# A change to a kernel

A Trainium2 kernel in Tile for eight cores. Each change is traced through the code before it is run; then its result is given, and at the end why.

## The reference

~~~python
import numpy as np
import jax
import jax.numpy as jnp
def _softmax(x, axis=-1):
    return jax.nn.softmax(x, axis=axis)
def _gelu(x):
    return jax.nn.gelu(x, approximate=True)
def _silu(x):
    return jax.nn.silu(x)
def _sigmoid(x):
    return jax.nn.sigmoid(x)
def _layernorm(x, axis=-1, eps=1e-05):
    m = jnp.mean(x, axis=axis, keepdims=True)
    v = jnp.var(x, axis=axis, keepdims=True)
    return (x - m) / jnp.sqrt(v + eps)
def _scatter_add(tgt, idx, src, axis=0):
    return tgt.at[idx].add(src)
def _segment_sum(src, seg, n):
    return jax.ops.segment_sum(src, seg, n)
kernel_name = 'mk_macaron_d1_jaxref_r4_7e7b45'
def setup_float32(seed: int=0):
    np.random.seed(seed)
    _w = jnp.asarray
    def _L0_attn_setup():
        import jax, jax.numpy as jnp
        import numpy as np
        DT = 0.01
        DAMP_MIN = 0.0005
        BATCH, SEQ, D_IN, N_STATE = (16, 512, 256, 128)
        key = jax.random.key(0)
        k1, k2, k3, k4, k5 = jax.random.split(key, 5)
        u = jax.random.normal(k1, (BATCH, SEQ, D_IN), jnp.float32)
        A_real = jnp.minimum(jax.random.normal(k2, (N_STATE,), jnp.float32) * 0.1 - DAMP_MIN, -DAMP_MIN)
        A_imag = jax.random.normal(k3, (N_STATE,), jnp.float32)
        B = jax.random.normal(k4, (N_STATE, D_IN), jnp.float32) * 0.02
        C = jax.random.normal(k5, (D_IN, N_STATE), jnp.float32) * 0.02
        return {'u': u, 'A_real': A_real, 'A_imag': A_imag, 'B': B, 'C': C}
    _L0_attn_in = _L0_attn_setup()
    def _L0_ffn_setup():
        import jax, jax.numpy as jnp
        import numpy as np
        B, S, D, E, F = (2, 512, 256, 8, 1024)
        key = jax.random.key(0)
        ks = jax.random.split(key, 4)
        return {'hidden_states': jax.random.normal(ks[0], (B, S, D), dtype=jnp.float32), 'Wr': jax.random.normal(ks[1], (D, E), dtype=jnp.float32) * (1.0 / np.sqrt(D)), 'W1': jax.random.normal(ks[2], (E, D, F), dtype=jnp.float32) * (1.0 / np.sqrt(D)), 'b1': jnp.zeros((E, F), dtype=jnp.float32), 'W2': jax.random.normal(ks[3], (E, F, D), dtype=jnp.float32) * (1.0 / np.sqrt(F)), 'b2': jnp.zeros((E, D), dtype=jnp.float32)}
    _L0_ffn_in = _L0_ffn_setup()
    _d = {'L0_attn_u': _L0_attn_in['u'], 'L0_attn_A_real': _L0_attn_in['A_real'], 'L0_attn_A_imag': _L0_attn_in['A_imag'], 'L0_attn_B': _L0_attn_in['B'], 'L0_attn_C': _L0_attn_in['C'], 'L0_ffn_Wr': _L0_ffn_in['Wr'], 'L0_ffn_W1': _L0_ffn_in['W1'], 'L0_ffn_b1': _L0_ffn_in['b1'], 'L0_ffn_W2': _L0_ffn_in['W2'], 'L0_ffn_b2': _L0_ffn_in['b2']}
    _x0 = _d['L0_attn_u']
    _d['L0_attn_u'] = jax.random.normal(jax.random.fold_in(jax.random.key(0), 1), (1, 4096, 256), dtype=_x0.dtype)
    del _x0
    return _d
def reference_float32(L0_attn_u, L0_attn_A_real, L0_attn_A_imag, L0_attn_B, L0_attn_C, L0_ffn_Wr, L0_ffn_W1, L0_ffn_b1, L0_ffn_W2, L0_ffn_b2):
    def _L0_attn_ref(u, A_real, A_imag, B, C):
        import jax, jax.numpy as jnp
        import numpy as np
        DT = 0.01
        DAMP_MIN = 0.0005
        BATCH, SEQ, D_IN, N_STATE = (16, 512, 256, 128)
        dt = jnp.float32(DT)
        a = (A_real + 1j * A_imag).astype(jnp.complex64)
        denom = 1.0 - dt / 2 * a
        a_disc = (1.0 + dt / 2 * a) / denom
        B_disc = jnp.sqrt(dt) * B.astype(jnp.complex64) / denom[:, None]
        Bu = jnp.einsum('btd,nd->tbn', u, B_disc)
        def step(h, bu_t):
            h = a_disc * h + bu_t
            return (h, h)
        h0 = jnp.zeros((u.shape[0], a.shape[0]), jnp.complex64)
        _, hs = jax.lax.scan(step, h0, Bu)
        y = jnp.einsum('tbn,dn->btd', hs.real, C)
        return y
    def _L0_ffn_ref(hidden_states, Wr, W1, b1, W2, b2):
        import jax, jax.numpy as jnp
        import numpy as np
        B, S, D, E, F = (2, 512, 256, 8, 1024)
        b, s, d = hidden_states.shape
        e = Wr.shape[1]
        x = hidden_states.reshape(b * s, d)
        router_logits = x @ Wr
        router_probs = jax.nn.softmax(router_logits, axis=-1)
        expert_idx = jnp.argmax(router_probs, axis=-1)
        p_max = jnp.max(router_probs, axis=-1, keepdims=True)
        def expert_mlp(w1, bb1, w2, bb2):
            h = jax.nn.gelu(x @ w1 + bb1, approximate=False)
            return h @ w2 + bb2
        outs = jax.vmap(expert_mlp)(W1, b1, W2, b2)
        onehot = jax.nn.one_hot(expert_idx, e, dtype=x.dtype)
        next_states = jnp.einsum('te,etd->td', onehot, outs)
        out = p_max * next_states
        return out.reshape(b, s, d)
    x = L0_attn_u
    x = x + 0.5 * _L0_ffn_ref(_layernorm(x, axis=-1), L0_ffn_Wr, L0_ffn_W1, L0_ffn_b1, L0_ffn_W2, L0_ffn_b2)
    x = x + _L0_attn_ref(_layernorm(x, axis=-1), L0_attn_A_real, L0_attn_A_imag, L0_attn_B, L0_attn_C)
    x = x + 0.5 * _L0_ffn_ref(_layernorm(x, axis=-1), L0_ffn_Wr, L0_ffn_W1, L0_ffn_b1, L0_ffn_W2, L0_ffn_b2)
    return x
_drawn_inputs = setup_float32
def setup_float32(seed=0):
    import zlib
    import numpy as np
    out = dict(_drawn_inputs(seed))
    spreads = {'L0_ffn_b1': (0.0, 0.279), 'L0_ffn_b2': (0.0, 0.1)}
    factors = {}
    for name, (base, spread) in spreads.items():
        noise = np.random.default_rng([zlib.crc32(name.encode()), seed]).standard_normal(out[name].shape)
        drawn = base * np.exp(spread * noise) if base else spread * noise
        out[name] = jnp.asarray(drawn.astype(out[name].dtype))
    for name, factor in factors.items():
        out[name] = (out[name] * factor).astype(out[name].dtype)
    return out
def setup_inputs():
    return {k: jnp.asarray(v).astype(jnp.bfloat16) for k, v in setup_float32(0).items()}
def reference(**inputs):
    out = reference_float32(**{k: v.astype(jnp.float32) for k, v in inputs.items()})
    return jax.tree.map(lambda v: v.astype(jnp.bfloat16), out)
~~~

## The kernel

This version passes the check below. Parts that the changes do not touch are left out, as marked.

~~~python
import math
from concourse import mybir
import concourse.bass as bass
from concourse.libnrt import PhysicalAddress, get_dma_mask_from_physical, logical_to_physical_core_id
F32 = mybir.dt.float32
BF16 = mybir.dt.bfloat16
F16 = mybir.dt.float16
ALU = mybir.AluOpType
ACTF = mybir.ActivationFunctionType
AX = mybir.AxisListType
E = 8
CAP = 64
def input_shard_spec():
    return {"L0_attn_u": (None, ("core_a", "core_b", "hbm"), None)}
class K:
    def __init__(self, tc, ins, outs, const, work, psum):
        self.tc, self.nc, self.ins, self.outs = tc, tc.nc, ins, outs
        self.c, self.w, self.ps = const, work, psum
    def bank(self, name, shape=None, dtype=F32, tag="h"):
        shape = shape or [128, 512]
        return self.ps.tile(shape, dtype, name=name, tag=tag)
    def loads(self):
        nc, c, ins = self.nc, self.c, self.ins
        self.x = c.tile([128, 4, 256], BF16, name="x")
        xin = ins["L0_attn_u"][0].rearrange("(p j) d -> p j d", j=4)
        for h in range(2):
            nc.sync.dma_start(out=self.x[:, 2 * h:2 * h + 2], in_=xin[:, 2 * h:2 * h + 2])
        self.wr = c.tile([128, 2, 8], BF16, name="wr")
        nc.scalar.dma_start(out=self.wr[:], in_=ins["L0_ffn_Wr"].rearrange("(k p) e -> p k e", p=128))
        self.bmat = c.tile([128, 256], BF16, name="bmat")
        self.cmat = c.tile([128, 2, 128], BF16, name="cmat")
        self.b1r = c.tile([64, 128], BF16, name="b1r")
        self.ari = c.tile([128, 2], BF16, name="ari")
        self.w1 = c.tile([128, 8, 2, 1024], BF16, name="w1")
        self.w2 = c.tile([128, 8, 8, 256], BF16, name="w2")
        self.b2 = c.tile([8, 256], BF16, name="b2")
        w1 = lambda e: nc.sync.dma_start(out=self.w1[:, e], in_=ins["L0_ffn_W1"][e].rearrange("(k p) f -> p k f", p=128))
        w1(0)
        for e in range(E):
            if e < E - 1:
                w1(e + 1)
            nc.sync.dma_start(out=self.w2[:, e], in_=ins["L0_ffn_W2"][e].rearrange("(k p) d -> p k d", p=128))
            if e == 0:
                nc.sync.dma_start(out=self.ari[:, 0:1], in_=ins["L0_attn_A_real"].rearrange("(n o) -> n o", o=1))
                nc.sync.dma_start(out=self.ari[:, 1:2], in_=ins["L0_attn_A_imag"].rearrange("(n o) -> n o", o=1))
                nc.sync.dma_start(out=self.b1r[:], in_=ins["L0_ffn_b1"].rearrange("e (k p) -> (e k) p", p=128))
            if e == 3:
                nc.sync.dma_start(out=self.b2[:], in_=ins["L0_ffn_b2"][:, :])
                nc.sync.dma_start(out=self.bmat[:], in_=ins["L0_attn_B"][:, :])
                nc.sync.dma_start(out=self.cmat[:], in_=ins["L0_attn_C"].rearrange("(k p) n -> p k n", p=128))
    def consts(self):
        nc, c = self.nc, self.c
        warm = c.tile([128, 1], F32, name="warm")
        nc.vector.memset(warm[:], 0.0)
        nc.scalar.activation(out=warm[:], in_=warm[:], func=ACTF.Gelu)
        self.ident = c.tile([128, 128], BF16, name="ident")
        nc.gpsimd.memset(self.ident[:], 1.0)
        nc.gpsimd.affine_select(out=self.ident[:], in_=self.ident[:], compare_op=ALU.is_equal, fill=0.0,
                                base=0, pattern=[[-1, 128]], channel_multiplier=1)
        self.ltri = c.tile([128, 128], BF16, name="ltri")
        nc.gpsimd.memset(self.ltri[:], 1.0)
        nc.gpsimd.affine_select(out=self.ltri[:], in_=self.ltri[:], compare_op=ALU.is_gt, fill=0.0,
                                base=0, pattern=[[1, 128]], channel_multiplier=-1)
        self.ones = c.tile([128, 128], BF16, name="ones")
        nc.vector.memset(self.ones[:], 1.0)
        self.idle = c.tile([128, 512], BF16, name="idle")
        nc.vector.memset(self.idle[:], 0.0)
        self.ones16 = c.tile([128, 64], F16, name="ones16")
        nc.vector.memset(self.ones16[:], 1.0)
        self.iota = c.tile([128, 512], F16, name="iota")
        nc.gpsimd.iota(self.iota[:], pattern=[[256, 8], [1, 64]], base=0, channel_multiplier=0,
                       allow_small_or_imprecise_dtypes=True)
        self.e256 = c.tile([1, 4, 8], BF16, name="e256")
        nc.gpsimd.iota(self.e256[:], pattern=[[0, 4], [256, 8]], base=0, channel_multiplier=0,
                       allow_small_or_imprecise_dtypes=True)
        self.rev = c.tile([128, 8], F32, name="rev")
        nc.gpsimd.iota(self.rev[:], pattern=[[-1, 8]], base=8, channel_multiplier=0,
                       allow_small_or_imprecise_dtypes=True)
        self.full = c.tile([128, 8], F32, name="full")
        nc.gpsimd.iota(self.full[:], pattern=[[256, 8]], base=CAP, channel_multiplier=0,
                       allow_small_or_imprecise_dtypes=True)
        self.up8 = c.tile([1, 8], F32, name="up8")
        nc.gpsimd.iota(self.up8[:], pattern=[[1, 8]], base=1, channel_multiplier=0,
                       allow_small_or_imprecise_dtypes=True)
        self.dn8 = c.tile([1, 8], F32, name="dn8")
        nc.gpsimd.iota(self.dn8[:], pattern=[[1, 8]], base=-8, channel_multiplier=0,
                       allow_small_or_imprecise_dtypes=True)
        self.ptsc = c.tile([128, 8], F32, name="ptsc")
        for s in range(2):
            nc.gpsimd.iota(self.ptsc[64 * s:64 * s + 64, :], pattern=[[256, 8]], base=0, channel_multiplier=1,
                           allow_small_or_imprecise_dtypes=True)
        self.mhalf = c.tile([128, 4], F32, name="mhalf")
        nc.gpsimd.memset(self.mhalf[:], -0.5)
    def warm(self, n):
        for _ in range(n):
            t = self.bank("idle_out")
            self.nc.tensor.matmul(t[:], lhsT=self.ones[:], rhs=self.idle[:], start=True, stop=True)
    def consts2(self):
        nc, c = self.nc, self.c
        bps = self.bank("bps", [128, 64], BF16)
        nc.tensor.transpose(bps[:], self.b1r[:], self.ident[0:64, 0:64])
        self.b1 = c.tile([128, 8, 8], F32, name="b1")
        nc.vector.tensor_copy(out=self.b1[:].rearrange("p e k -> p (e k)"), in_=bps[:])
    def consts3(self):
        nc, c = self.nc, self.c
        self.bt = c.tile([128, 2, 128], BF16, name="bt")
        self.ct = c.tile([128, 266], BF16, name="ct")
        tp = self.bank("tpb", [128, 2, 2, 128], BF16, tag="m")
        for k in range(2):
            nc.tensor.transpose(tp[:, 0, k], self.bmat[:, k * 128:(k + 1) * 128], self.ident[:])
            nc.tensor.transpose(tp[:, 1, k], self.cmat[:, k, :], self.ident[:])
        nc.scalar.copy(out=self.bt[:], in_=tp[:, 0])
        nc.scalar.copy(out=self.ct[:, 0:256].rearrange("p (k d) -> p k d", k=2), in_=tp[:, 1])
    def consts4(self):
        nc = self.nc
        cw = self.bank("cw", [128, 10], tag="m")
        for i in range(4):
            nc.tensor.matmul(cw[:], lhsT=self.cmat[:, i % 2, :], rhs=self.wrh[:, i // 2, i % 2, :], start=(i == 0), stop=(i == 3))
        nc.scalar.copy(out=self.ct[:, 256:266], in_=cw[:])
    def tables(self):
        nc, c = self.nc, self.c
        g = nc.gpsimd
        TT = lambda o, a, b, op: g.tensor_tensor(out=o, in0=a, in1=b, op=op)
        t = lambda n, *w: c.tile([128, *(w or (1,))], F32, name=n)
        cneg1, chalf = t("cneg1"), t("chalf")
        g.memset(cneg1[:], -1.0)
        g.memset(chalf[:], 0.5)
        z = t("z", 2)
        g.tensor_scalar(out=z[:], in0=self.ari[:], scalar1=0.005, scalar2=0.0, op0=ALU.mult, op1=ALU.add)
        zr, zi = z[:, 0:1], z[:, 1:2]
        mp, sq, den, rden = t("mp", 2), t("sq", 2), t("den"), t("rden")
        g.tensor_scalar(out=mp[:, 0:1], in0=zr, scalar1=-1.0, scalar2=1.0, op0=ALU.mult, op1=ALU.add)
        g.tensor_scalar(out=mp[:, 1:2], in0=zr, scalar1=1.0, scalar2=1.0, op0=ALU.mult, op1=ALU.add)
        omz, opz = mp[:, 0:1], mp[:, 1:2]
        TT(sq[:, 0:1], omz, omz, ALU.mult)
        TT(sq[:, 1:2], zi, zi, ALU.mult)
        TT(den[:], sq[:, 0:1], sq[:, 1:2], ALU.add)
        TT(rden[:], den[:], cneg1[:], ALU.pow)
        self.tab = (z, mp, sq, rden, cneg1, chalf)
    def tables_a(self):
        nc, c = self.nc, self.c
        g = nc.gpsimd
        TT = lambda o, a, b, op: g.tensor_tensor(out=o, in0=a, in1=b, op=op)
        t = lambda n, *w: c.tile([128, *(w or (1,))], F32, name=n)
        z, mp, sq, rden, cneg1, chalf = self.tab
        zi, omz, opz = z[:, 1:2], mp[:, 0:1], mp[:, 1:2]
        a, be, tmp = t("a", 2), t("be", 2), t("tmp", 2)
        TT(tmp[:, 0:1], opz, omz, ALU.mult)
        TT(tmp[:, 0:1], tmp[:, 0:1], sq[:, 1:2], ALU.subtract)
        TT(tmp[:, 1:2], zi, zi, ALU.add)
        TT(a[:], tmp[:], rden[:].to_broadcast([128, 2]), ALU.mult)
        TT(be[:, 0:1], omz, rden[:], ALU.mult)
        TT(be[:, 1:2], zi, rden[:], ALU.mult)
        g.tensor_scalar(out=be[:], in0=be[:], scalar1=0.1, scalar2=0.0, op0=ALU.mult, op1=ALU.add)
        self.nbi = t("nbi")
        g.tensor_scalar(out=self.nbi[:], in0=be[:, 1:2], scalar1=-1.0, scalar2=0.0, op0=ALU.mult, op1=ALU.add)
        self.be = be
        a2, r2, self.r, rr = t("a2", 2), t("r2"), t("r"), t("rr")
        TT(a2[:], a[:], a[:], ALU.mult)
        TT(r2[:], a2[:, 0:1], a2[:, 1:2], ALU.add)
        g.tensor_scalar(out=r2[:], in0=r2[:], scalar1=1e-30, scalar2=0.0, op0=ALU.max, op1=ALU.add)
        TT(self.r[:], r2[:], chalf[:], ALU.pow)
        TT(rr[:], self.r[:], cneg1[:], ALU.pow)
        self.a, self.rr = a, rr
    def cmul(self, eng, out, x, p, L, s=""):
        t = lambda n, *w: self.c.tile([128, *w], F32, name=n + s, tag=n + s)
        s1, s2 = t("s1", 2, 256), t("s2", 2, 256)
        eng.tensor_tensor(out=s1[:, :, 0:L], in0=x, in1=p[:, 0:1].to_broadcast([128, 2, L]), op=ALU.mult)
        eng.tensor_tensor(out=s2[:, :, 0:L], in0=x[:, ::-1], in1=p[:, 1:2].to_broadcast([128, 2, L]), op=ALU.mult)
        eng.tensor_tensor(out=out[:, 0], in0=s1[:, 0, 0:L], in1=s2[:, 0, 0:L], op=ALU.subtract)
        eng.tensor_tensor(out=out[:, 1], in0=s1[:, 1, 0:L], in1=s2[:, 1, 0:L], op=ALU.add)
    def tables_b(self):
        nc, c = self.nc, self.c
        g = nc.gpsimd
        TT = lambda o, a, b, op: g.tensor_tensor(out=o, in0=a, in1=b, op=op)
        t = lambda n, *w: c.tile([128, *(w or (1,))], F32, name=n)
        self.u, self.rt = t("u", 2, 513), t("rt", 513)
        u, rt = self.u, self.rt
        g.memset(u[:, 0, 0:1], 1.0)
        g.memset(u[:, 1, 0:1], 0.0)
        g.memset(rt[:, 0:1], 1.0)
        TT(u[:, :, 1], self.a[:], self.rr[:].to_broadcast([128, 2]), ALU.mult)
        g.tensor_copy(out=rt[:, 1:2], in_=self.r[:])
        L = 1
        while L < 256:
            lo, hi = slice(1, L + 1), slice(L + 1, 2 * L + 1)
            self.cmul(g, u[:, :, hi], u[:, :, lo], u[:, :, L:L + 1], L)
            TT(rt[:, hi], rt[:, lo], rt[:, L:L + 1].to_broadcast([128, L]), ALU.mult)
            L *= 2
    def tables_v(self):
        nc, u, rt = self.nc, self.u, self.rt
        lo, hi = slice(1, 257), slice(257, 513)
        m = self.c.tile([128, 2, 256], F32, name="um")
        pr, pi = u[:, 0, 256:257], u[:, 1, 256:257]
        nc.scalar.activation(out=m[:, 0], in_=u[:, 1, lo], func=ACTF.Copy, scale=pi)
        nc.scalar.activation(out=m[:, 1], in_=u[:, 1, lo], func=ACTF.Copy, scale=pr)
        nc.scalar.activation(out=rt[:, hi], in_=rt[:, lo], func=ACTF.Copy, scale=rt[:, 256:257])
        self.um = m
    def tables_v2(self):
        nc, u, m = self.nc, self.u, self.um
        lo, hi = slice(1, 257), slice(257, 513)
        pr, pi = u[:, 0, 256:257], u[:, 1, 256:257]
        nc.vector.scalar_tensor_tensor(out=u[:, 0, hi], in0=u[:, 0, lo], scalar=pr, in1=m[:, 0], op0=ALU.mult, op1=ALU.subtract)
        nc.vector.scalar_tensor_tensor(out=u[:, 1, hi], in0=u[:, 0, lo], scalar=pi, in1=m[:, 1], op0=ALU.mult, op1=ALU.add)
    def tables_c(self):
        u, rt, c = self.u, self.rt, self.c
        TT = lambda o, a, b, op: self.nc.gpsimd.tensor_tensor(out=o, in0=a, in1=b, op=op)
        rev = lambda ap: ap[:, ::-1].rearrange("n (p j) -> n j p", j=4)
        self.atv = c.tile([128, 2, 4, 128], BF16, name="atv")
        for i in range(2):
            TT(self.atv[:, i], rev(u[:, i, 0:512]), rev(rt[:, 0:512]), ALU.mult)
    def tables_d(self):
        nc, c = self.nc, self.c
        g = nc.gpsimd
        TT = lambda o, a, b, op: g.tensor_tensor(out=o, in0=a, in1=b, op=op)
        t = lambda n, *w: c.tile([128, *(w or (1,))], F32, name=n)
# ... lines 217 to 229 left out
    def tables_e(self):
        nc, c = self.nc, self.c
        g = nc.gpsimd
        cr = self.cr
        t = lambda n, *w: c.tile([128, *(w or (1,))], F32, name=n)
# ... lines 235 to 242 left out
    def tables_late(self):
        nc, c = self.nc, self.c
        self.ub = c.tile([128, 2, 512], F16, name="ub")
        self.ubt = c.tile([128, 2, 512], F32, name="ubt")
        ui = self.u[:, 1, 0:512]
        nc.scalar.activation(out=self.ubt[:, 0], in_=ui, func=ACTF.Copy, scale=self.nbi[:])
        nc.scalar.activation(out=self.ubt[:, 1], in_=ui, func=ACTF.Copy, scale=self.be[:, 0:1])
    def tables_ub(self):
        for i in range(2):
            self.nc.vector.scalar_tensor_tensor(out=self.ub[:, i], in0=self.u[:, 0, 0:512], scalar=self.be[:, i:i + 1], in1=self.ubt[:, i],
                                                op0=ALU.mult, op1=ALU.add)
    def tables_kt(self):
        nc = self.nc
        self.kt = self.c.tile([128, 2, 4, 128], BF16, name="kt")
        tp = self.bank("tpk", [128, 2, 4, 128], BF16, tag="m")
        for i in range(2):
            for j in range(4):
                nc.tensor.transpose(tp[:, i, j], self.atv[:, i, j], self.ident[:])
        nc.scalar.copy(out=self.kt[:], in_=tp[:])
    def rstd_of(self, var, s, n):
        g = self.nc.gpsimd
        rstd = self.w.tile([128, n], F32, name=f"rstd{s}")
        ve = self.w.tile([128, n], F32, name=f"ve{s}")
        g.tensor_scalar(out=ve[:], in0=var, scalar1=1e-5, scalar2=0.0, op0=ALU.add, op1=ALU.add)
        g.tensor_tensor(out=rstd[:], in0=ve[:], in1=self.mhalf[:, 0:n], op=ALU.pow)
        return rstd
    def xj(self, j):
        return self.acc[j // 2][:, j % 2]
    def add_x(self):
        nc = self.nc
        self.acc = [self.bank(f"acc{h}", [128, 2, 256], tag=f"acc{h}") for h in range(2)]
        for j in range(4):
            nc.tensor.matmul(self.xj(j), lhsT=self.ident[:], rhs=self.x[:, j], start=(j % 2 == 0), stop=False, skip_group_check=True)
    def first_logits(self):
        nc, c, V = self.nc, self.c, self.nc.vector
        xt = self.w.tile([128, 2, 2, 2, 128], BF16, name="xtr1")
        sps = self.bank("sps", [128, 8], tag="m")
# ... lines 280 to 288 left out
        st = self.w.tile([128, 2, 6], F32, name="str")
        var = self.var1 = self.w.tile([128, 4, 2], F32, name="var1")
        ssum = c.tile([128, 8], F32, name="ssum")
        wrc = c.tile([128, 2, 10], F32, name="wrc")
        self.wrh = c.tile([128, 2, 2, 10], BF16, name="wrh")
# ... lines 294 to 303 left out
        self.ident16 = c.tile([128, 128], F16, name="ident16")
# ... lines 305 to 310 left out
    def ffn(self, lps, s, hook, mid):
        nc, w = self.nc, self.w
        V = nc.vector
        b3 = lambda ap: ap.unsqueeze(2).to_broadcast([128, 4, 8])
        be_ = lambda ap: ap.unsqueeze(1).to_broadcast([128, 4, 8])
        t8 = lambda n, dt=F32: w.tile([128, 4, 8], dt, name=f"{n}{s}")
        t4 = lambda n: w.tile([128, 4], F32, name=f"{n}{s}")
        src = self.xj if s == 2 else (lambda j: self.x[:, j])
        nm = w.tile([128, 4, 2], F32, name=f"nm{s}")
        var = self.var1 if s == 1 else w.tile([128, 4, 2], F32, name=f"var{s}")
# ... lines 321 to 331 left out
        mx = t4("mx")
        V.tensor_reduce(out=mx[:], in_=lg, axis=AX.X, op=ALU.max)
        d, oh = t8("d"), t8("oh", BF16)
        V.tensor_tensor(out=d[:], in0=lg, in1=b3(mx[:]), op=ALU.subtract)
        key, km = t8("key"), t4("km")
        V.scalar_tensor_tensor(out=key[:], in0=d[:], scalar=0.0, in1=be_(self.rev[:]), op0=ALU.is_ge, op1=ALU.mult)
        V.tensor_reduce(out=km[:], in_=key[:], axis=AX.X, op=ALU.max)
        V.tensor_tensor(out=oh[:], in0=key[:], in1=b3(km[:]), op=ALU.is_equal)
        pps = self.bank(f"pps{s}", [128, 4, 8], tag="y")
# ... lines 341 to 348 left out
        if s == 2:
            st = w.tile([128, 2, 6], F32, name=f"stf{s}")
# ... lines 351 to 354 left out
        V.tensor_tensor(out=pe[:], in0=pps[:], in1=oh[:], op=ALU.mult)
        V.tensor_reduce(out=col[:], in_=pe[:], axis=AX.X, op=ALU.add)
        junk = w.tile([128, 256], BF16, name=f"junk{s}")
        for j in (2, 3):
# ... lines 359 to 364 left out
        xc = w.tile([128, 4, 256], BF16, name=f"xc{s}")
        for j in [2 * h + i for h in hs for i in range(2)]:
            nc.scalar.activation(out=xc[:, j], in_=src(j), func=ACTF.Identity, bias=nm[:, j, 0:1])
        P = w.tile([128, 4, 512], F16, name=f"P{s}", tag="P")
        xg = w.tile([128, 2, 8, 2, 64], BF16, name=f"xg{s}", tag="xg")
        gps = {}
        for h in hs:
            for j in (2 * h, 2 * h + 1):
                V.tensor_scalar(out=P[:, j], in0=self.iota[:], scalar1=col[:, j:j + 1], scalar2=rstd[h][:, j % 2:j % 2 + 1], op0=ALU.is_equal, op1=ALU.mult)
            gp = [self.bank(f"gps{s}{h}{q}", [128, 2, 256]) for q in range(2)]
            gps[h] = gp
# ... lines 376 to 392 left out
        PT = w.tile([128, 8, 256], BF16, name=f"PT{s}", tag="PT")
        oht = w.tile([8, 4, 128], BF16, name=f"oht{s}")
        ctb = w.tile([128, 2, 256], F16, name=f"ctb{s}")
        nc.scalar.activation(out=th[:], in_=th[:], func=ACTF.Tanh, scale=0.5)
        ctp = self.bank(f"ctp{s}", [128, 2, 2, 128], tag="m")
        dgs = [[w.tile([128, 128], F16, name=f"dg{s}{i}{j}") for j in range(4)] for i in range(2)]
        ohp = t8("ohp", BF16)
        def weights0(j):
            nc.scalar.activation(out=dgs[0][j][:], in_=self.ident16[:], func=ACTF.Copy, scale=col[:, j:j + 1])
        def weights1():
            V.tensor_scalar(out=num[:], in0=th[:], scalar1=1.0, scalar2=None, op0=ALU.add)
            V.tensor_scalar(out=dn[:], in0=th[:], scalar1=-1.0, scalar2=1.0, op0=ALU.mult, op1=ALU.add)
            V.reciprocal(out=dn[:], in_=dn[:])
            V.tensor_tensor(out=num[:], in0=num[:], in1=dn[:], op=ALU.mult)
        def weights2():
            V.tensor_reduce(out=p05[:], in_=num[:], axis=AX.X, op=ALU.add)
            V.tensor_scalar(out=p05[:], in0=p05[:], scalar1=2.0, scalar2=None, op0=ALU.mult)
            V.reciprocal(out=p05[:], in_=p05[:])
            V.tensor_tensor(out=ohp[:], in0=oh[:], in1=b3(p05[:]), op=ALU.mult)
        def weights2b():
            for j in range(4):
                V.tensor_scalar(out=dgs[1][j][:], in0=self.ident16[:], scalar1=p05[:, j:j + 1], scalar2=None, op0=ALU.mult)
        def weights3():
            for i in range(2):
                for j in range(4):
                    h = j // 2
                    nc.tensor.matmul(ctp[64 * h:64 * h + 64, i, j % 2], lhsT=self.ones16[:], rhs=dgs[i][j][:], start=True, stop=True)
            nc.scalar.copy(out=ctb[:].rearrange("p i t -> p (i t)"), in_=ctp[:].rearrange("p i j t -> p (i j t)"))
        def weights4():
            otp = self.bank(f"otp{s}", [8, 4, 128], BF16, tag="m")
            for j in range(4):
                nc.tensor.transpose(otp[:, j], ohp[:, j], self.ident[:])
            nc.scalar.copy(out=oht[:], in_=otp[:])
        ysb = w.tile([128, 8, 256], BF16, name=f"ysb{s}", tag="ysb")
        hts = {}
        def slots(e):
            V.scalar_tensor_tensor(out=PT[:, e], in0=ctb[:, 0], scalar=self.ptsc[:, e:e + 1], in1=ctb[:, 1], op0=ALU.is_equal, op1=ALU.mult)
        def up(e):
            hb = w.tile([128, 8, 128], BF16, name=f"hb{s}{e}", tag="hb")
            ht = w.tile([128, 8, 128], BF16, name=f"ht{s}{e}", tag="ht")
# ... lines 433 to 443 left out
        def down(e):
            ht = hts.pop(e)
            yp = self.bank(f"yp{s}{e}", [128, 256], tag="y")
            for f in range(8):
                nc.tensor.matmul(yp[:], lhsT=ht[:, f], rhs=self.w2[:, e, f], start=(f == 0), stop=(f == 7))
            nc.scalar.copy(out=ysb[:, e], in_=yp[:])
        def back(e, hs):
            for j in range(2):
                for h in hs:
                    nc.tensor.matmul(self.acc[h][:, j], lhsT=PT[64 * h:64 * h + 64, e, j * 128:(j + 1) * 128],
                                     rhs=ysb[64 * h:64 * h + 64, e], start=False, stop=(e == 7), skip_group_check=True)
        cnt = w.tile([1, 2, 2, 8], F32, name=f"cnt{s}")
        flag = w.tile([1, 2], mybir.dt.int32, name=f"flag{s}")
        def spilled():
            fps = self.bank(f"fps{s}", [1, 32], tag="m")
            nc.tensor.matmul(fps[:], lhsT=self.ones[:, 0:1], rhs=oh[:].rearrange("p j e -> p (j e)"), start=True, stop=True)
            nc.scalar.copy(out=cnt[:].rearrange("o h j e -> o (h j e)"), in_=fps[:])
        def spilled2():
            top = w.tile([1, 8], F32, name=f"top{s}")
            last = w.tile([1, 2, 8], F32, name=f"last{s}")
            V.tensor_tensor(out=cnt[:, :, 0], in0=cnt[:, :, 0], in1=cnt[:, :, 1], op=ALU.add)
            V.tensor_tensor(out=top[:], in0=cnt[:, 0, 0], in1=cnt[:, 1, 0], op=ALU.max)
            V.scalar_tensor_tensor(out=last[:, 0], in0=top[:], scalar=float(CAP), in1=self.up8[:], op0=ALU.is_gt, op1=ALU.mult)
            V.scalar_tensor_tensor(out=last[:, 1], in0=top[:], scalar=float(CAP), in1=self.dn8[:], op0=ALU.is_gt, op1=ALU.mult)
            V.tensor_reduce(out=flag[:, 0:1], in_=last[:, 0], axis=AX.X, op=ALU.max)
            V.tensor_reduce(out=flag[:, 1:2], in_=last[:, 1], axis=AX.X, op=ALU.min)
            return top
        for e in range(E):
            up(e)
            if e >= 1:
                down(e - 1)
            if e == 1:
                weights1()
                spilled()
            if e in (1, 2):
                weights0(2 * e - 2)
                weights0(2 * e - 1)
            if e == 2:
                weights2()
            if e == 3:
                weights2b()
                top = spilled2()
            if e == 4:
                weights3()
            if e == 6:
                weights4()
            for q in {5: (0, 1, 2), 6: (3,), 7: (4, 5, 6, 7)}.get(e, ()):
                slots(q)
            hook(e)
        for e in range(6):
            back(e, (0, 1))
        self.spill(s, flag, top, pe, col, p05, xc, rstd)
        for j in range(4):
            nc.tensor.matmul(self.xj(j), lhsT=oht[:, j], rhs=self.b2[:], start=False, stop=False, skip_group_check=True)
        down(7)
        hook(8)
        for h in range(2):
            back(6, (h,))
            back(7, (h,))
    def spill(self, s, flag, top, pe, col, p05, xc, rstd):
        nc, w, tc = self.nc, self.w, self.tc
        n = nc.values_load(flag[:, 0:1], min_val=0, max_val=8)
        with tc.If(n > 0, preferred_fallthrough_block=False):
            self.spill_slots(s, flag, n, col, p05, xc, rstd)
            self.spill_all(s, top, pe, p05, xc, rstd)
    def spill_slots(self, s, flag, n, col, p05, xc, rstd):
        nc, w, tc, V = self.nc, self.w, self.tc, self.nc.vector
        low = w.tile([1, 1], mybir.dt.int32, name=f"low{s}", tag="low")
        V.tensor_scalar(out=low[:], in0=flag[:, 1:2], scalar1=1.0, scalar2=8.0, op0=ALU.mult, op1=ALU.add)
        first = nc.values_load(low[:], min_val=0, max_val=7)
        with tc.For_i(first, n) as e:
            one = bass.ds(e, 1)
            cm = w.tile([128, 4], F32, name=f"spc{s}", tag="spc")
            V.tensor_tensor(out=cm[:], in0=col[:], in1=self.full[:, one].to_broadcast([128, 4]), op=ALU.subtract)
            P = w.tile([128, 2, 4, 64], F16, name=f"spP{s}", tag="spP")
            for j in range(4):
                V.tensor_scalar(out=P[:, 0, j], in0=self.iota[:, 0:64], scalar1=cm[:, j:j + 1], scalar2=rstd[j // 2][:, j % 2:j % 2 + 1],
                                op0=ALU.is_equal, op1=ALU.mult)
            gp = self.bank(f"spg{s}", [128, 2, 2, 64])
            for k in range(2):
                for j in range(4):
                    nc.tensor.matmul(gp[:, k, j // 2], lhsT=xc[:, j, k * 128:(k + 1) * 128], rhs=P[:, 0, j], start=(j % 2 == 0), stop=(j % 2 == 1))
            xg = w.tile([128, 2, 128], BF16, name=f"spg{s}", tag="spg")
            nc.scalar.copy(out=xg[:], in_=gp[:].rearrange("p k h r -> p k (h r)"))
            for j in range(4):
                V.tensor_scalar(out=P[:, 1, j], in0=self.iota[:, 0:64], scalar1=cm[:, j:j + 1], scalar2=p05[:, j:j + 1],
                                op0=ALU.is_equal, op1=ALU.mult)
            hb = w.tile([128, 8, 128], BF16, name=f"sphb{s}", tag="sphb")
            ht = w.tile([128, 8, 128], BF16, name=f"spht{s}", tag="spht")
            for q in range(2):
                hp = self.bank(f"spu{s}{q}", [128, 4, 128])
                for f in range(4 * q, 4 * q + 4):
                    for k in range(2):
                        nc.tensor.matmul(hp[:, f - 4 * q], lhsT=self.w1[:, one, k, f * 128:(f + 1) * 128].rearrange("p o f -> p (o f)"),
                                         rhs=xg[:, k], start=(k == 0), stop=(k == 1))
                V.tensor_tensor(out=hb[:, 4 * q:4 * q + 4], in0=hp[:],
                                in1=self.b1[:, one, 4 * q:4 * q + 4].rearrange("p o f -> p (o f)").unsqueeze(2).to_broadcast([128, 4, 128]), op=ALU.add)
                nc.scalar.activation(out=ht[:, 4 * q:4 * q + 4], in_=hb[:, 4 * q:4 * q + 4], func=ACTF.Gelu)
            tp = self.bank(f"spt{s}", [128, 2, 128])
            for j in range(4):
                h = j // 2
                nc.tensor.matmul(tp[64 * h:64 * h + 64, j % 2], lhsT=P[:, 1, j], rhs=self.ident16[:], start=True, stop=True)
            PT = w.tile([128, 2, 128], BF16, name=f"spPT{s}", tag="spPT")
            V.tensor_copy(out=PT[:], in_=tp[:])
            yp = self.bank(f"spy{s}", [128, 256])
            for f in range(8):
                nc.tensor.matmul(yp[:], lhsT=ht[:, f], rhs=self.w2[:, one, f].rearrange("p o d -> p (o d)"), start=(f == 0), stop=(f == 7))
            yo = w.tile([128, 256], BF16, name=f"spo{s}", tag="spo")
            V.tensor_copy(out=yo[:], in_=yp[:])
            for j in range(2):
                for h in range(2):
                    nc.tensor.matmul(self.acc[h][:, j], lhsT=PT[64 * h:64 * h + 64, j], rhs=yo[64 * h:64 * h + 64],
                                     start=False, stop=False, skip_group_check=True)
    def spill_all(self, s, top, pe, p05, xc, rstd):
        nc, w, tc = self.nc, self.w, self.tc
        ends = w.tile([1, 2, 8], F32, name=f"spe{s}", tag="spe")
        endi = w.tile([1, 2], mybir.dt.int32, name=f"spi{s}", tag="spi")
        for i, r in enumerate((self.up8[:], self.rev[0:1])):
            nc.vector.scalar_tensor_tensor(out=ends[:, i], in0=top[:], scalar=2.0 * CAP, in1=r, op0=ALU.is_gt, op1=ALU.mult)
        nc.vector.tensor_reduce(out=ends[:, :, 0], in_=ends[:], axis=AX.X, op=ALU.max)
        nc.vector.tensor_copy(out=endi[:, 0:1], in_=ends[:, 0, 0:1])
        nc.vector.tensor_scalar(out=endi[:, 1:2], in0=ends[:, 1, 0:1], scalar1=-1.0, scalar2=8.0, op0=ALU.mult, op1=ALU.add)
        n = nc.values_load(endi[:, 0:1], min_val=0, max_val=8)
        with tc.If(n > 0, preferred_fallthrough_block=False):
            first = nc.values_load(endi[:, 1:2], min_val=0, max_val=7)
            over = w.tile([128, 4, 8], F32, name=f"spv{s}", tag="spv")
            lim = w.tile([128, 8], F32, name=f"spl{s}", tag="spl")
            nc.vector.tensor_scalar(out=lim[:], in0=self.full[:], scalar1=float(CAP), scalar2=None, op0=ALU.add)
            nc.vector.tensor_tensor(out=over[:], in0=pe[:], in1=lim[:].unsqueeze(1).to_broadcast([128, 4, 8]), op=ALU.is_ge)
            wt = w.tile([128, 4, 8], F32, name=f"spw{s}", tag="spw")
            nc.vector.tensor_tensor(out=wt[:], in0=over[:], in1=p05[:].unsqueeze(2).to_broadcast([128, 4, 8]), op=ALU.mult)
            xn = w.tile([128, 4, 256], BF16, name=f"spx{s}", tag="spx")
            for j in range(4):
                nc.vector.tensor_scalar(out=xn[:, j], in0=xc[:, j], scalar1=rstd[j // 2][:, j % 2:j % 2 + 1], scalar2=None, op0=ALU.mult)
            xt = w.tile([128, 2, 4, 128], BF16, name=f"spt{s}", tag="spt")
            for k in range(2):
                tp = self.bank(f"spp{s}{k}", [128, 4, 128], BF16)
                for j in range(4):
                    nc.tensor.transpose(tp[:, j], xn[:, j, k * 128:(k + 1) * 128], self.ident[:])
                nc.vector.tensor_copy(out=xt[:, k], in_=tp[:])
            with tc.For_i(first, n) as e:
                one = bass.ds(e, 1)
                ht = w.tile([128, 8, 512], BF16, name=f"sph{s}", tag="sph")
                bs = w.tile([128, 8], F32, name=f"spb{s}", tag="spb")
                nc.vector.tensor_copy(out=bs[:].unsqueeze(1), in_=self.b1[:, one])
                ws = w.tile([128, 4], F32, name=f"sps{s}", tag="sps")
                nc.vector.tensor_copy(out=ws[:].unsqueeze(2), in_=wt[:, :, one])
                for f in range(8):
                    hp = self.bank(f"spq{s}{f}")
                    for k in range(2):
                        nc.tensor.matmul(hp[:], lhsT=self.w1[:, one, k, f * 128:(f + 1) * 128].rearrange("p o f -> p (o f)"),
                                         rhs=xt[:, k].rearrange("d j p -> d (j p)"), start=(k == 0), stop=(k == 1))
                    nc.scalar.activation(out=ht[:, f], in_=hp[:], func=ACTF.Gelu, bias=bs[:, f:f + 1])
                for j in range(4):
                    yp = self.bank(f"spy{s}{j}", [128, 256])
                    for f in range(8):
                        nc.tensor.matmul(yp[:], lhsT=ht[:, f, j * 128:(j + 1) * 128], rhs=self.w2[:, one, f].rearrange("p o d -> p (o d)"),
                                         start=(f == 0), stop=(f == 7))
                    yo = w.tile([128, 256], BF16, name=f"spo{s}{j}", tag="spo")
                    nc.vector.tensor_scalar(out=yo[:], in0=yp[:], scalar1=ws[:, j:j + 1], scalar2=None, op0=ALU.mult)
                    nc.tensor.matmul(self.xj(j), lhsT=self.ident[:], rhs=yo[:], start=False, stop=False, skip_group_check=True)
    def ssm(self):
        nc, w, tc, g = self.nc, self.w, self.tc, self.nc.gpsimd
        V = nc.vector
        s0, i0 = self.rstd, self.irstd
        xc = w.tile([128, 4, 256], F16, name="xcs")
        st = w.tile([128, 4, 6], F32, name="sts")
        pair = lambda n, *a: [w.tile([128, 2, *a], F32, name=f"{n}{h}") for h in range(2)]
        mv, nb, ve, rstd, ratio = pair("mv", 2), pair("nbs"), pair("ves"), pair("rstds"), pair("ratio")
        sd = w.tile([128, 4], F32, name="sds")
        self.lx = w.tile([128, 4, 8], F32, name="lx")
        self.lxm = w.tile([128, 4, 2], F32, name="lxm")
        for h in range(2):
            for j in range(2):
                V.bn_stats(out=st[:, 2 * h + j], in_=self.xj(2 * h + j))
            for j in range(2):
                V.bn_aggr(out=mv[h][:, j], in_=st[:, 2 * h + j])
            V.tensor_scalar(out=ve[h][:], in0=mv[h][:, :, 1], scalar1=1e-5, scalar2=None, op0=ALU.add)
            V.scalar_tensor_tensor(out=nb[h][:], in0=mv[h][:, :, 0], scalar=-1.0, in1=s0[h][:], op0=ALU.mult, op1=ALU.mult)
            g.tensor_tensor(out=rstd[h][:], in0=ve[h][:], in1=self.mhalf[:, 0:2], op=ALU.pow)
            if h == 0:
                g.tensor_tensor(out=ratio[h][:], in0=rstd[h][:], in1=i0[h][:], op=ALU.mult)
        for j in range(4):
            nc.scalar.activation(out=xc[:, j], in_=self.xj(j), func=ACTF.Identity, bias=nb[j // 2][:, j % 2:j % 2 + 1], scale=s0[j // 2][:, j % 2:j % 2 + 1])
        for h in range(2):
            g.tensor_tensor(out=sd[:, 2 * h:2 * h + 2], in0=ve[h][:], in1=rstd[h][:], op=ALU.mult)
        dg = [w.tile([128, 128], F16, name=f"dgs{j}") for j in range(4)]
        kts = [w.tile([128, 2, 128], F16, name=f"kts{j}") for j in range(4)]
        for h in range(2):
            if h:
                V.tensor_tensor(out=ratio[h][:], in0=rstd[h][:], in1=i0[h][:], op=ALU.mult)
            for o, i in ((dg, lambda j: self.ident16[:]), (kts, lambda j: self.kt[:, :, j]))[::1 - 2 * h]:
                for j in (2 * h, 2 * h + 1):
                    V.tensor_scalar(out=o[j][:], in0=i(j), scalar1=ratio[h][:, j % 2:j % 2 + 1], scalar2=None, op0=ALU.mult)
        self.warm(6)
        gp = self.bank("gp", [128, 2, 256], tag="y")
        tx = [self.bank(f"txs{k}", [128, 4, 128]) for k in range(2)]
        xt = w.tile([128, 2, 4, 128], F16, name="xts")
        def G(j):
            for i in range(2):
                nc.tensor.matmul(gp[:, i], lhsT=kts[j][:, i], rhs=xc[:, j], start=(j == 0 and i == 0), stop=(j == 3), skip_group_check=True)
        def T(j):
            for k in range(2):
                nc.tensor.matmul(tx[k][:, j], lhsT=xc[:, j, k * 128:(k + 1) * 128], rhs=dg[j][:], start=True, stop=True)
        T(0)
        T(1)
        for k in range(2):
            nc.scalar.copy(out=xt[:, k, 0:2], in_=tx[k][:, 0:2])
        G(0)
        G(1)
        G(2)
        G(3)
        T(2)
        T(3)
        for k in range(2):
            nc.scalar.copy(out=xt[:, k, 2:4], in_=tx[k][:, 2:4])
        es = w.tile([128, 2], F32, name="es")
        ej = w.tile([128, 256], F32, name="ej")
        for i in range(2):
            V.scalar_tensor_tensor(out=ej[:], in0=gp[:, i], scalar=1.0, in1=self.bmat[:], op0=ALU.mult, op1=ALU.mult,
                                   accum_out=es[:, i:i + 1])
        wps = [self.bank(f"wp{i}", [128, 4, 128]) for i in range(2)]
        for wp in wps:
            for k in range(2):
                nc.tensor.matmul(wp[:].rearrange("n j p -> n (j p)"), lhsT=self.bt[:, k], rhs=xt[:, k].rearrange("d j p -> d (j p)"),
                                 start=(k == 0), stop=(k == 1))
        lps = self.bank("lps2", [128, 2, 4, 10], tag="m")
        for j in range(4):
            for n, (q, k) in enumerate((q, k) for q in range(2) for k in range(2)):
                nc.tensor.matmul(lps[:, 0, j], lhsT=xt[:, k, j], rhs=self.wrh[:, q, k], start=(j == 0 and n == 0), stop=(n == 3), skip_group_check=True)
        every = w.tile([128, 8, 2], F32, name="every")
        with tc.collective(replica_groups=[list(range(8))], shared_outs=[every[:]], sems=1) as cc:
            (recv,) = cc.sems
            cc.remote_dma_broadcast_einops(every[:], es[:], remote_sem=recv, repeat="R p f -> S p R f")
            cc.wait_inc(recv, 16, acquire=[every[:]])
        tv = lambda ap: ap.rearrange("n (p j) -> n p j", j=4)
        hc = w.tile([128, 2, 512], BF16, name="hc")
        v = [w.tile([128, 512], F32, name=f"v{i}") for i in range(2)]
        gs = [w.tile([128, 512], BF16, name=f"g{i}") for i in range(2)]
        wsb = w.tile([128, 4, 128], F32, name="wsb")
# ... lines 684 to 689 left out
        hin = w.tile([128, 2], F32, name="hin")
        hj = w.tile([128, 16], F32, name="hj")
# ... lines 692 to 705 left out
    def finish(self):
        nc, tc = self.nc, self.tc
        res = self.c.tile([128, 2, 2, 256], BF16, name="res")
        groups = [((1,), (h,)) for h in range(2)] + [((r, r + 1), (h,)) for h in range(2) for r in (4, 2, 6)]
        every = [self.c.tile([128, len(rs), len(hs), 2, 256], BF16, name=f"allout{q}") for q, (rs, hs) in enumerate(groups)]
        out = self.outs[0][0].rearrange("(r p h j) d -> p r h (j d)", r=8, p=128, h=2)
        nc.scalar.copy(out=res[:, 0], in_=self.acc[0][:])
        nc.vector.tensor_copy(out=res[:, 1], in_=self.acc[1][:])
        with tc.collective(replica_groups=[list(range(8))], shared_outs=[t[:] for t in every], sems=len(groups)) as cc:
            for arm in tc.SwitchCoreId([mybir.EngineType.Pool], n=128):
# ... lines 716 to 736 left out
def kernel(tc, ins, outs):
    with tc.sbuf_pool(name="const", bufs=1) as const, tc.sbuf_pool(name="work", bufs=1) as work, \
            tc.psum_pool(name="psum", bufs=1) as psum:
        orig = work.tile
        def wtile(shape, dtype, name=None, tag=None):
            return orig(shape, dtype, name=name, tag=tag or name, bufs={"hb": 2, "ht": 3}.get(tag, 1))
        class W: tile = staticmethod(wtile)
        porig = psum.tile
        def ptile(shape, dtype, name=None, tag=None):
            return porig(shape, dtype, name=name, tag=tag, bufs={"h": 4}.get(tag, 1))
        class PS: tile = staticmethod(ptile)
        k = K(tc, ins, outs, const, W, PS)
        k.spid = tc.nc.sync.partition_id()
        k.pid = tc.nc.gpsimd.partition_id()
        k.loads()
        k.consts()
        ET = mybir.EngineType
        def hook(e):
# ... lines 755 to 765 left out
            if e == 7:
                k.tables_late()
                k.irstd = [k.w.tile([128, 2], F32, name=f"irstd{h}") for h in range(2)]
                for h in range(2):
                    tc.nc.vector.reciprocal(out=k.irstd[h][:], in_=k.rstd[h][:])
                k.tables_ub()
            if e == 8:
                k.tables_kt()
        def mid():
            k.tables()
            k.tables_a()
            k.tables_b()
# ... lines 778 to 786 left out
~~~

## The check

Each version is built for the chip and then run in the instruction-level simulator with its race detector on. The run must end, and the outputs must be finite and agree with the reference within bounds. A version can fail by a data race, a semaphore race, a deadlock, NaN or inf, wrong values, a read of memory that it has not written, or a refusal by the build. The simulator fills memory that was never written with NaN and refuses most reads of bytes that still belong to an earlier tile. Tile gives a tile its slot at its first write; tiles of one tag take their slots in the order in which the code first writes them, while other ready work may be reordered; a deadlock over slots is found when the kernel is built.

## Change 1, to the kernel above

~~~diff
--- before.py
+++ after.py
@@ -9,7 +9,7 @@
 ACTF = mybir.ActivationFunctionType
 AX = mybir.AxisListType
 E = 8
-CAP = 64
+CAP = 20
 def input_shard_spec():
     return {"L0_attn_u": (None, ("core_a", "core_b", "hbm"), None)}
 class K:
@@ -70,6 +70,8 @@
         self.iota = c.tile([128, 512], F16, name="iota")
         nc.gpsimd.iota(self.iota[:], pattern=[[256, 8], [1, 64]], base=0, channel_multiplier=0,
                        allow_small_or_imprecise_dtypes=True)
+        for e in range(8):
+            nc.gpsimd.memset(self.iota[:, e * 64 + 20:e * 64 + 64], -1.0)
         self.e256 = c.tile([1, 4, 8], BF16, name="e256")
         nc.gpsimd.iota(self.e256[:], pattern=[[0, 4], [256, 8]], base=0, channel_multiplier=0,
                        allow_small_or_imprecise_dtypes=True)
@@ -89,6 +91,9 @@
         for s in range(2):
             nc.gpsimd.iota(self.ptsc[64 * s:64 * s + 64, :], pattern=[[256, 8]], base=0, channel_multiplier=1,
                            allow_small_or_imprecise_dtypes=True)
+        for s in range(2):
+            q = self.ptsc[64 * s:64 * s + 64, :]
+            nc.gpsimd.affine_select(out=q, in_=q, compare_op=ALU.is_gt, fill=-1.0, base=20, pattern=[[0, 8]], channel_multiplier=-1)
         self.mhalf = c.tile([128, 4], F32, name="mhalf")
         nc.gpsimd.memset(self.mhalf[:], -0.5)
     def warm(self, n):
@@ -560,9 +565,10 @@
         endi = w.tile([1, 2], mybir.dt.int32, name=f"spi{s}", tag="spi")
         for i, r in enumerate((self.up8[:], self.rev[0:1])):
             nc.vector.scalar_tensor_tensor(out=ends[:, i], in0=top[:], scalar=2.0 * CAP, in1=r, op0=ALU.is_gt, op1=ALU.mult)
-        nc.vector.tensor_reduce(out=ends[:, :, 0], in_=ends[:], axis=AX.X, op=ALU.max)
-        nc.vector.tensor_copy(out=endi[:, 0:1], in_=ends[:, 0, 0:1])
-        nc.vector.tensor_scalar(out=endi[:, 1:2], in0=ends[:, 1, 0:1], scalar1=-1.0, scalar2=8.0, op0=ALU.mult, op1=ALU.add)
+        endf = w.tile([1, 2], F32, name=f"spj{s}", tag="spj")
+        nc.vector.tensor_reduce(out=endf[:], in_=ends[:], axis=AX.X, op=ALU.max)
+        nc.vector.tensor_copy(out=endi[:, 0:1], in_=endf[:, 0:1])
+        nc.vector.tensor_scalar(out=endi[:, 1:2], in0=endf[:, 1:2], scalar1=-1.0, scalar2=8.0, op0=ALU.mult, op1=ALU.add)
         n = nc.values_load(endi[:, 0:1], min_val=0, max_val=8)
         with tc.If(n > 0, preferred_fallthrough_block=False):
             first = nc.values_load(endi[:, 1:2], min_val=0, max_val=7)
~~~

### Trace

1. The hunks, in diff order.
   - `CAP = 20`: used in `self.full` (base=CAP), in `spilled2` (float(CAP)), and in `spill_all` (2.0 * CAP, and lim).
   - `self.iota` [128, 512] F16: eight added gpsimd memsets write -1.0 into columns e*64+20 to e*64+63.
   - `self.ptsc` [128, 8] F32: two added in-place `affine_select` calls, on partitions 0-63 and 64-127.
   - `spill_all`: a new work tile `endf` [1, 2] F32, tag "spj", takes the `tensor_reduce` result. It replaces the reduce into `ends[:, :, 0]`, and two readers move to `endf`.
   - No PSUM bank, semaphore or DMA is touched by hand.

2. The memsets. The iota pattern `[[256, 8], [1, 64]]` gives column e*64+r the value 256e+r, at most 1855, which F16 holds exactly. For e=0 the memset covers columns 20-63, for e=3 columns 212-255, for e=7 columns 468-511. All lie inside 512. The target is SBUF and the engine GpSimd, which is legal. The neighbours on that engine are the iota before, which writes the same tile, and the e256 iota after, which writes another one. The Trainium skill's GPSIMD page warns that consecutive Pool instructions are no barrier between cores, but each core handles its own 16 partitions here, and Tile tracks the write-after-write on the tile. Closed for order; the values are taken up in step 5.

3. The ptsc edit. `base=20, pattern=[[0, 8]], channel_multiplier=-1` with `is_gt` keeps an element where 20 - p > 0. The strict reading agrees with `ltri`, whose pattern yields j - p > 0. The partition index restarts in each slice, as the iota above it needs in order to give row 64 the value 256e. So rows r=0..19 keep 256e+r and rows 20..63 become -1. `in_=q` and `out=q` have the same shape and alignment, as in the `ident` call. In `slots(e)`, `PT` compares `ctb[:, 0]` (token columns, all nonnegative) with ptsc, so a -1 row yields zero there. This access closes.

4. The main path. `P[:, j]` is `iota == col`, with col = 256e+pos. How col is formed is partly left out, but the match against a slot iota starting at 256e makes pos zero-based. With pos 0..19 there is one match in block e. With pos 20 or more, columns 20-63 hold -1 and col is never -1, so there is none. Empty slots gather zeros, and their outputs are removed by the zero rows of PT. The first 20 tokens of each expert and half are therefore handled once here.

5. Who else reads `self.iota`? `spill_slots` does, twice: `V.tensor_scalar(out=P[:, 0, j], in0=self.iota[:, 0:64], scalar1=cm[:, j:j + 1], ...)`, and again for `P[:, 1, j]` with p05. Those 64 columns were 0..63; now they are 0..19 followed by 44 copies of -1. `cm` is `col - full`, with `full` = 256e+20, so cm = pos-20 for tokens of expert e.
   - pos=20: cm=0, matches column 0. Correct.
   - pos=30: cm=10, matches column 10.
   - pos=39: cm=19, matches column 19.
   - pos=40: cm=20, no match, left to `spill_all`.
   - pos=0: cm=-20, no match.
   - pos=19: cm=-1, and columns 20 to 63 all hold -1. That is 44 matches.
   Can a token of another expert give -1? That needs 256k+pos-20=-1 with k nonzero. At most 256 tokens lie in a half, so pos is at most 255, and none fits.

6. Does some later line cancel the 44 matches? For each of rows 20..63, `gp` accumulates `xc` times `P[:, 0, j]`, so every row holds the normalised token at pos 19. `hb`, `ht` and `yp` compute the true expert output in each of these rows. Then `tp` is `P[:, 1, j]` against `ident16`, so `PT[64 * h + r]` holds p05 at that token for r=20..63. The last matmul, `lhsT=PT[64 * h:64 * h + 64, j], rhs=yo[64 * h:64 * h + 64]`, contracts over all 64 rows and adds 44 times p05*y into `self.acc[h]`. ptsc is not consulted in this path, and no mask on cm exists. The same token also receives its proper p05*y from the main path, so it ends with 45 contributions instead of one.

7. Does the spill run at all? `n` is the max of `(top > 20) * up8`, and top is the larger half's count per expert. Each core holds 512 tokens, 256 per half, each routed to one of 8 experts. The average per expert in a half is 32, so some expert has at least 32 tokens in that half. Its top exceeds 20 and flag column 0 is at least 1. The minimum of `(top > 20) * dn8`, plus 8, gives the first such expert, and `For_i(first, n)` visits it. A position 19 exists there, so the 44-fold addition happens in each feed-forward pass on every core, whatever the inputs. At CAP=64 the range 0..63 held no -1, which is why token 63 (cm=-1) found no match before.

8. The size of the error. The extra is 44*p05*y, with p05 about half the routing probability. Even a small expert output makes this several times the ordinary contribution, on up to 16 tokens per core per pass. The SSM then carries the altered rows along the sequence. Everything is finite: layer norm rescales the rows and no reciprocal meets zero from this. Wrong values rather than inf are the consequence.

9. The `spill_all` rewrite. `ends` [1, 2, 8] is fully written by the two `scalar_tensor_tensor` calls before the reduce along X gives `endf` [1, 2]. The old form wrote into its own input; the new one does not. `endi[:, 0:1]` reads `endf[:, 0:1]` and `endi[:, 1:2]` becomes 8 minus `endf[:, 1:2]`. With rev 8..1, the first expert e=2 gives a max of 6 and a start of 2, and up8 gives the exclusive end. Both columns have a writer before their readers. Eight bytes in a new tag is negligible growth. `over` is `pe >= 256e+40`, the complement of slots 0..39, and unselected entries of pe are 0, below every lim (at least 40). This block is right.

10. Does an earlier failure come first? The If and loop code was already in the built kernel, so its instructions are unchanged apart from `endf`. In the spill loop P's two planes, both halves of `tp`, all of `gp`, `ht` and `PT` are written before being read, so no unwritten read appears. `gp` and `tp` hold several groups in one bank, but each group finishes before the next start. The PSUM page says start clears bits and not data, so finished sums survive. The index bounds 0..7 on `first` hold, since the block is entered only with n > 0. Parts of `ffn`, `hook` and `kernel` are left out and are not needed for this.

11. Weighing. The only fault found is the collision of the filler -1 in `self.iota[:, 0:64]` with cm=-1 at position 19. It is certain on every schedule by the count in step 7. Nothing in the changed build operands or the ordering points to a refusal, race or hang before it. The forecast is a run that ends with finite outputs that disagree strongly with the reference.

Verdict before the run: it gives wrong values (chance of passing: 3 in 100).

### Result

The version gave wrong values.

~~~text
AssertionError: relative error 1.346876e+00 > 2e-2
assert 1.346876244853143 < 0.02
~~~

## Trying a fix

Steps 5 and 6 found it: the relative error of 1.346876e+00 against 2e-2 is the 44-fold match between filler -1 in `self.iota[:, 0:64]` and `cm` at position 19. The filler must lie outside every value of both `col` and `cm`.

~~~diff
--- before.py
+++ after.py
@@ -72,5 +72,5 @@
                        allow_small_or_imprecise_dtypes=True)
         for e in range(8):
-            nc.gpsimd.memset(self.iota[:, e * 64 + 20:e * 64 + 64], -1.0)
+            nc.gpsimd.memset(self.iota[:, e * 64 + 20:e * 64 + 64], -4096.0)
         self.e256 = c.tile([1, 4, 8], BF16, name="e256")
         nc.gpsimd.iota(self.e256[:], pattern=[[0, 4], [256, 8]], base=0, channel_multiplier=0,
~~~

With positions 0 to 255, `cm` runs from -1812 to 2027 and `col` is never negative, so -4096, exact in F16, matches neither. Position 19 then counts once; slots 20 to 39 and the later tokens keep their paths. The -1 in `ptsc` meets only nonnegative columns. No tile, wait or instruction is added. What remains is a second fault in `spill_all`, now likely to run often, that the large error hid. Chance of passing: 90 in 100.

The patched version passed the check.

The pass bears out the cause and cures the fault: filler -4096 lies outside `cm` and `col`, so no token matches a filler column, and those past slot 39 are left to `spill_all`. Nothing of the change is given up and no order is added; no other printed place needs mending. The range rests on `col` being 256e plus position, whose forming lines are partly left out. The `ptsc` and `endf` hunks were not tested alone, and the patched version was not run on a chip.

## Why change 1 failed

The deciding rule is the code's own `ALU.is_equal`: an unused slot stays unused only if its filler equals no key of any reader. `spill_slots` shifts the key by `self.full`, so a negative filler is not safe by its sign. Before the change the table held only real slot numbers from 0 up, which no negative `cm` could equal. The fault is arithmetic that a chip would carry out alike; not run there.

The trace in hindsight. The forecast was right, by the true cause. Steps 5 to 7 decided it, and they hold. Step 10 overlooks that the constants `2.0 * CAP` and `float(CAP)` inside `spill_all` changed along with `endf`, and step 8's "several times" is 44 times for an expert output of any size; neither alters the forecast. Step 4 rests on `col` = 256e+position, whose forming lines are partly left out, though `self.full` and the slot table imply it. The pass of the patched version, with only the filler changed, shows that the `ptsc` edit and the `endf` rewrite do not fail this check; whether its inputs enter the inner block of `spill_all` is not printed.

To carry over. When unused entries of a comparison table are filled with a sentinel, take every reader of the table, shifted keys included, and check that the sentinel equals no key that any reader can bring; a value outside every reader's range of keys is a simple way to get this.
